# A change to a kernel

A Trainium2 kernel in raw Bass. Each change is traced through the code before it is run; then its result is given, and at the end why.

## The inputs

From the reference program:

~~~python
kernel_name = 'mk_xattn_ffn_d1_seqx_r2_6a9774'
~~~

The reference program's inputs, by name, type and shape:

~~~text
x: float32 [8, 512, 2048]
ctx_4096: float32 [8, 512, 2048]
L0_ffn_gate: float32 [8, 16]
L0_ffn_kernel: float32 [2048, 2048]
L0_ffn_bias: float32 [2048]
L0_ffn_lora_A: float32 [16, 32, 2048]
L0_ffn_lora_B: float32 [16, 2048, 32]
L0_ffn_lora_A_shared: float32 [32, 2048]
L0_ffn_lora_B_shared: float32 [2048, 32]
~~~

## The kernel

This version passes the check below. Parts that the changes do not touch are left out, as marked.

~~~python
from contextlib import ExitStack
import concourse.bass as bass
import numpy as np
from concourse import mybir
FP32 = mybir.dt.float32
FP16 = mybir.dt.float16
F32R = mybir.dt.float32r
U32 = mybir.dt.uint32
ALU = mybir.AluOpType
ACT = mybir.ActivationFunctionType
AXX = mybir.AxisListType.X
P = 128
B, L, D = 8, 512, 2048
TT = L // P
GC = 512
GPB = D // GC
NG = B * GPB
CT = GC // P
HALF = L // 2
TOPK = int(2 * np.log(L))
NT = B * TT
KT = D // P
NL, RANK = 16, 32
NLT = NL * RANK // P
EPS = 1e-5
NEG = float(np.float32(-3.0e38))
WSCALE = 2.0 ** 14
TSCALE = 2.0 ** 10
QSCALE = 2.0 ** 9
HSCALE = 1024.0
AXSCALE = 2.0 ** -21
ER, EI, OR, OI = range(4)
TURN = (2, 3, 0, 1)
# ... lines 34 to 51 left out
        return np.ascontiguousarray(a.reshape(2, P, 4, P).transpose(1, 0, 2, 3), dtype=dt)
    high = fwd_w.astype(np.float16).astype(np.float64)
    pair = np.stack([lay(high, np.float16), lay(fwd_w - high, np.float16)], axis=1)
    return lay(fwd, np.float32), pair, np.ascontiguousarray(inv, dtype=np.float32)
def ahead(b, g, k):
    c = (g + k) // GPB
    return (b + c if c else b), (g + k) % GPB
def piece(b, g, h):
    return 2 * GPB * b + 2 * g + h - GPB * B
def later(b, i):
    return not (isinstance(b, int) and b == 0 and i == 0)
def build(nc, x, ctx, gateT, w, bias, lora_a, lora_bT, lora_as, lora_bsT, fwd_tab, inv_tab, eye, rank_sel, nyq_mask, fwd_pair, out):
# ... lines 64 to 73 left out
    with ExitStack() as outer:
        def sb(name, shape, dt=FP32, where=outer):
            return where.enter_context(nc.sbuf_tensor(name, shape, dt))
        def sem(name, where=outer):
            return where.enter_context(nc.semaphore(name))
        ident = sb("ident", [P, P])
# ... lines 80 to 89 left out
        ps = outer.enter_context(nc.psum_tensor("ps", [P, 8, 512], FP32))
        mid = ExitStack()
        ft = sb("ft", [P, 2, 4, P], FP32, mid)
        fp = sb("fp", [P, 2, 2, 4, P], FP16, mid)
        it = sb("it", [P, 4, HALF], FP32, mid)
        nyq = sb("nyq", [P, 1], FP32, mid)
# ... lines 96 to 98 left out
        cgl = nc.alloc_sbuf_tensor_at("cgl", [P, 2, TT, GC], F32R, offset=cg_at)
# ... lines 100 to 113 left out
        with ExitStack() as st:
# ... lines 115 to 152 left out
            with nc.Block() as block:
# ... lines 154 to 203 left out
                def _(pe):
# ... lines 205 to 216 left out
                    for i in range(8):
                        if i >= 4:
                            pe.wait_ge(s_bt_out, i - 3)
                        for k in range(NLT):
                            last = nc.tensor.matmul(ps[:, 4 + i % 4, :],
# ... lines 222 to 226 left out
                def _(dve):
# ... lines 228 to 239 left out
                    for t in range(2 * TT):
                        dve.wait_ge(s_xs[t % TT], 16 * (t // TT + 1))
                        for c in range(TT):
                            last = nc.vector.bn_stats(bn[:, t, 6 * c:6 * c + 6], xs[:, t % TT, c * 512:(c + 1) * 512])
                        last.then_inc(s_xs_used, 1)
                    dve.wait_ge(s_xs_used, 2 * TT)
                    for t in range(2 * TT):
                        last = nc.vector.bn_aggr(mv[:, t, :], bn[:, t, :])
# ... lines 248 to 269 left out
                    for k, scale in enumerate((a_scale, b_scale)):
                        nc.vector.tensor_scalar(scale[:, :], rpow[:, k:k + 1], 16384.0, None, ALU.mult)
                    link(nc.vector.tensor_scalar(d_back[:, :], pow2[:, 0:1], pow2[:, 1:2], 1.0 / (16384.0 ** 2 * HSCALE * AXSCALE),
                                                 ALU.mult, ALU.mult))
        with ExitStack() as st:
            qa = sb("qa", [P, 2, GC], FP32, st)
# ... lines 276 to 281 stand in the diff
            spo = sb("spo", [P, 2, 2, 2, GC], FP32, st)
            mr = sb("mr", [P, 4, GC], FP32, st)
            mi = sb("mi", [P, 4, GC], FP32, st)
            mhr = sb("mhr", [P, 2, GC], FP32, st)
            mhi = sb("mhi", [P, 2, GC], FP32, st)
            cp = sb("cp", [P, 4, GC], FP32, st)
            op = sb("op", [P, 2, 4, GC], FP32, st)
            eo = sb("eo", [P, CT, L], FP32, st)
            cr = sb("cr", [P, CT, L], FP32, st)
            wd = sb("wd", [P, CT, L], FP32, st)
            wt = sb("wt", [P, 2, 4, GC], FP16, st)
            m16 = sb("m16", [P, CT, 16], FP32, st)
            m12 = sb("m12", [P, CT, TOPK], FP32, st)
            nmax = sb("nmax", [P, CT], FP32, st)
            zsum = sb("zsum", [P, CT], FP32, st)
            rz = sb("rz", [P, CT], FP32, st)
# ... lines 298 to 307 stand in the diff
            wcl = wc[:, :].bitcast(FP16)[:, 0:D // 2]
            s_xr = sem("s_xr", st)
            s_st = sem("s_st", st)
            s_xrow = sem("s_xrow", st)
            s_wc = sem("s_wc", st)
            s_wst = sem("s_wst", st)
            tab_hi = sem("tab_hi", st)
            tab_lo = sem("tab_lo", st)
# ... lines 316 to 321 left out
            q_hi = sem("q_hi", st)
            q_lo = sem("q_lo", st)
            q_spec = sem("q_spec", st)
# ... lines 325 to 331 stand in the diff
            corr_spec = sem("corr_spec", st)
            corr_out = sem("corr_out", st)
            own = sem("own", st)
# ... lines 335 to 340 left out
            w_scaled = sem("w_scaled", st)
            w_ready = sem("w_ready", st)
            wt_spec = sem("wt_spec", st)
            wt_hi = sem("wt_hi", st)
            wt_lo = sem("wt_lo", st)
            w_spec = sem("w_spec", st)
            oprod = sem("oprod", st)
# ... lines 348 to 350 left out
            out_spec = sem("out_spec", st)
            out_add = sem("out_add", st)
            row_used = sem("row_used", st)
            ve_ok = sem("ve_ok", st)
            rsn_ok = sem("rsn_ok", st)
            s_wx = sem("s_wx", st)
            wx_used = sem("wx_used", st)
            top_ok = sem("top_ok", st)
            topall_ok = sem("topall_ok", st)
# ... lines 360 to 369 stand in the diff
                    def load_row(b, g):
                        if later(b, g):
                            sp.wait_ge(u_sub, 2 * (GPB * b + g))
                        load_v_row(sp, b, g)
                    def load_query(b, g):
                        sp.wait_ge(q_spec, 4 * (GPB * b + g) - 4)
                        load_x(sp, b, g)
                    def load_context(b, g):
                        sp.wait_ge(a_spec, 4 * (GPB * b + g) - 4)
# ... lines 379 to 448 left out
                def _(pool):
                    def subtract_row(b, g):
                        m, k = GPB * b + g, g % 2
                        pool.wait_ge(s_c[k], 16 * (2 * b + g // 2 + 1))
                        pool.wait_ge(s_v, 16 * m + 16)
                        row = vrow[:, :].unsqueeze(1).broadcast_to([P, 2, GC])
                        for h in (1, 0):
                            nc.gpsimd.tensor_tensor(cg[:, k, 2 * h:2 * h + 2, :], cg[:, k, 2 * h:2 * h + 2, :], row, ALU.subtract).then_inc(u_sub, 1)
                    def rest_of_u(b, g):
                        m, k = GPB * b + g, g % 2
                        for i, h in enumerate((1, 0)):
                            pool.wait_ge(u_hi, 2 * m + i + 1)
                            nc.gpsimd.tensor_tensor(cgl[:, k, 2 * h:2 * h + 2, :], cg[:, k, 2 * h:2 * h + 2, :], uh[:, 2 * h:2 * h + 2, :],
                                                    ALU.subtract).then_inc(u_lo, 1)
# ... lines 463 to 482 left out
                    def out_sums(b, g):
# ... lines 484 to 486 left out
                        for h in range(2):
# ... lines 488 to 495 left out
                            nc.gpsimd.tensor_tensor(op[:, 0, i, :], mi[:, 0, :], mi[:, 1, :], ALU.subtract).then_inc(op_sum, 1)
                            if h == 0:
                                pool.wait_ge(oprod, 8 * n + 4)
                                nc.gpsimd.tensor_tensor(op[:, 1, r, :], mhr[:, 0, :], mhr[:, 1, :], ALU.add).then_inc(op_sum, 1)
                                nc.gpsimd.tensor_tensor(op[:, 1, i, :], mhi[:, 0, :], mhi[:, 1, :], ALU.subtract).then_inc(op_sum, 1)
                    def next_rows(b):
                        pool.wait_ge(ve_ok, b + 1)
                        pool.wait_ge(cols_ok, 2 * b + 2)
                        nc.gpsimd.tensor_tensor(rsn[:, :], ve1[:, :], half[:, :], ALU.pow).then_inc(rsn_ok, 1)
                        pool.wait_ge(rsn_ok, 2 * b + 1)
# ... lines 506 to 522 stand in the diff
                    rest_of_q(0, 0)
                    subtract_row(0, 1)
                    fold_q(0, 1)
                    rest_of_u(0, 1)
# ... lines 527 to 532 stand in the diff
                        for g in range(GPB):
                            step(b, g, True, True, True, True)
                    pool.wait_ge(top_ok, 1)
                    nc.gpsimd.partition_all_reduce(wtop[:, 1:2], wtop[:, 0:1], P, bass.bass_isa.ReduceOp.max).then_inc(topall_ok, 1)
                    with pool.Fori(B // 2, B - 2) as b:
# ... lines 538 to 544 left out
                def _(act):
                    def normalise(b, g):
                        k = g % 2
                        if g == 0 and later(b, g):
                            if not isinstance(b, int) or b > 1:
                                act.wait_ge(rsn_ok, 2 * b - 2)
                            nc.scalar.activation(rsb[:, :], rsn[:, :], ACT.Copy).then_inc(cols_ok, 1)
                            nc.scalar.activation(nbb[:, :], nbn[:, :], ACT.Copy).then_inc(cols_ok, 1)
                            act.wait_ge(cols_ok, 2 * b)
                        act.wait_ge(s_x[k], 16 * (2 * b + g // 2 + 1))
                        for t in range(TT):
                            nc.scalar.activation(xg[:, k, t, :], xg[:, k, t, :], ACT.Identity,
                                                 bias=nbb[:, t:t + 1], scale=rsb[:, t:t + 1]).then_inc(q_norm, 1)
                    def high_of_q(b, g):
# ... lines 559 to 561 left out
                        for h, src in enumerate((qa[:, :, :], xg[:, k, 0:2, :])):
                            act.wait_ge(q_fold, 2 * m + h + 1)
                            nc.scalar.activation(qh[:, 2 * h:2 * h + 2, :], src, ACT.Copy).then_inc(q_hi, 1)
                    def high_of_u(b, g):
                        m, k = GPB * b + g, g % 2
                        if later(b, g):
                            act.wait_ge(a_spec, 4 * m)
                        for i, h in enumerate((1, 0)):
                            act.wait_ge(u_sub, 2 * m + i + 1)
                            nc.scalar.activation(uh[:, 2 * h:2 * h + 2, :], cg[:, k, 2 * h:2 * h + 2, :], ACT.Copy).then_inc(u_hi, 1)
                    def turn_row(b, g):
# ... lines 573 to 607 stand in the diff
                        act.wait_ge(top12_ok, m + 1)
                        for j in range(CT):
# ... lines 610 to 627 stand in the diff
                            act.wait_ge(s_wst, 32 * m)
                        act.wait_ge(s_wc, 16 * m + 16)
                        nc.scalar.activation(wch[:, :], wc[:, :], ACT.Copy, scale=w_scale[:, 0:1]).then_inc(wch_ok, 1)
                    def sum_of_weights(b, g):
# ... lines 632 to 698 stand in the diff
                            for i, (tab, val) in enumerate(((0, 0), (1, 0), (0, 1))):
                                last = nc.tensor.matmul(ps[:, bank, :], fp[:, tab, k, kind, :], pair[val][:, 2 * part + k, :],
                                                        start=(k == 0 and i == 0), stop=(k == 1 and i == 2))
                        return last
                    def c_spectrum(b, g):
                        m, k = GPB * b + g, g % 2
                        pe.wait_ge(u_lo, 2 * m + 1)
# ... lines 706 to 771 stand in the diff
                        transpose_w(b, g)
                        if lead:
                            q_spectrum(*ahead(b, g, 1))
                        weight_spectra(b, g, lead)
                        if lead:
# ... lines 777 to 793 stand in the diff
                        for g in range(GPB):
                            step(b, g, True, True)
                    for g in range(GPB):
# ... lines 797 to 825 stand in the diff
                                                       op0=ALU.mult, op1=ALU.subtract).then_inc(wcl_ok, 1)
                    def weight_scales():
                        dve.sem_clear(own)
# ... lines 829 to 831 left out
                        nc.vector.tensor_scalar(wtop[:, 1:2], wtop[:, 1:2], 1e-30, None, ALU.max).then_inc(own, 1)
                        dve.wait_ge(own, 1)
                        nc.vector.tensor_scalar(wtop[:, 2:3].bitcast(U32), wtop[:, 1:2].bitcast(U32), 0x7F800000, None, ALU.bitwise_and).then_inc(own, 1)
                        dve.wait_ge(own, 2)
                        nc.vector.reciprocal(wtop[:, 3:4], wtop[:, 2:3]).then_inc(own, 1)
# ... lines 837 to 863 stand in the diff
                        dve.wait_ge(c_out, 4 * n + 4)
                        split = "p (a r) c -> p a r c"
                        for h in range(2):
                            if h == 0:
                                dve.wait_ge(cp_sum, 2 * n + (4 if lead else 2))
# ... lines 869 to 875 stand in the diff
                            else:
                                v_r, v_i, z_r, z_i = spo[:, k, :, :, :], spo[:, k, :, ::-1, :], spo[:, k, 1, :, :], spo[:, k, 1, ::-1, :]
                            nc.vector.tensor_tensor(mr[:, :, :].rearrange(split, a=2), wlh, v_r, ALU.mult).then_inc(oprod, 1)
                            if h == 1:
                                dve.wait_ge(op_sum, 6 * n + 2)
                            nc.vector.tensor_tensor(mi[:, :, :].rearrange(split, a=2), wlh, v_i, ALU.mult).then_inc(oprod, 1)
                            if h == 1:
                                dve.wait_ge(op_sum, 6 * n + 4)
                            nc.vector.tensor_tensor(mhr[:, :, :], wl, z_r, ALU.mult).then_inc(oprod, 1)
                            nc.vector.tensor_tensor(mhi[:, :, :], wl, z_i, ALU.mult).then_inc(oprod, 1)
                        dve.wait_ge(oprod, 8 * n + 7)
# ... lines 887 to 893 stand in the diff
                        nc.vector.tensor_tensor(cr[:, :, 0:HALF], eo[:, :, 0:HALF], eo[:, :, HALF:L], ALU.add).then_inc(own, 1)
                        nc.vector.tensor_tensor(cr[:, :, HALF:L], eo[:, :, 0:HALF], eo[:, :, HALF:L], ALU.subtract).then_inc(own, 1)
                        dve.wait_ge(own, 2)
                        for j in range(CT):
                            nc.vector.max(m16[:, j, 0:8], cr[:, j, :]).then_inc(own, 1)
# ... lines 899 to 906 stand in the diff
                        dve.wait_ge(own, 13)
                        nc.vector.memset(m16[:, :, TOPK:16], NEG).then_inc(own, 1)
                        dve.wait_ge(own, 14)
                        for j in range(CT):
                            nc.vector.match_replace(eo[:, j, :], m16[:, j, 8:16], eo[:, j, :], NEG).then_inc(top12_ok if j == 0 else own, 1)
                        dve.wait_ge(z_ok, 4 * m + 4)
                        if later(b, g):
                            dve.wait_ge(wt_spec, 4 * m)
                        nc.vector.reciprocal(rz[:, :], zsum[:, :]).then_inc(rz_ok, 1)
# ... lines 916 to 962 stand in the diff
            w_lo = sb("w_lo", [P, KT, D], FP16, st)
            a_f = sb("a_f", [P, 2, KT, RANK], FP32, st)
            a_hi = sb("a_hi", [P, KT, 2, RANK], FP16, st)
            a_lo = sb("a_lo", [P, KT, 2, RANK], FP16, st)
            xt = sb("xt", [P, 2, D], FP32, st)
            h = sb("h", [P, D], FP32, st)
            h_hi = sb("h_hi", [P, 2, KT, P], FP16, st)
            h_lo = sb("h_lo", [P, 2, KT, P], FP16, st)
            b_f = sb("b_f", [4 * RANK, D], FP32, st)
            b_hi = sb("b_hi", [4 * RANK, D], FP16, st)
# ... lines 973 to 994 left out
            ve_ok = sem("ve_ok", st)
# ... lines 996 to 1011 left out
            with nc.Block() as block:
# ... lines 1013 to 1038 left out
                    def step(b, t, more):
                        n = TT * b + t
                        sp.wait_ge(y_ok, 4 * n + 4)
                        sp.dma_start(out_t[b, :, t, :], xt[:, t % 2, :]).then_inc(s_out[t % 2], 16)
                        if more:
                            if t == 0 and not (isinstance(b, int) and b == B - 1):
                                sp.wait_ge(ab_lo, 2 * b + 2)
                                load_ab(b + 1)
                            sp.wait_ge(s_out[t % 2], 16 * (2 * b + t // 2 + 1))
                            load(*ahead(b, t, 2))
                            if t == TT - 2 and not (isinstance(b, int) and b == B - 1):
                                sp.wait_ge(vl_ok, TT * b + TT)
                                load_last(b + 1)
# ... lines 1052 to 1079 left out
                def _(act):
                    def normalise(b, t):
                        n, k = TT * b + t, t % 2
                        act.wait_ge(vl_ok, n + 1)
                        act.wait_ge(nb_ok, n + 1)
                        if later(b, t):
                            act.wait_ge(ht_spec, 4 * n)
                        nc.scalar.activation(h[:, :], xt[:, k, :], ACT.Identity, bias=nb2[:, 0:1], scale=rs2[:, 0:1]).then_inc(h_ok, 1)
# ... lines 1088 to 1101 left out
                    def high_of_ab(b):
# ... lines 1103 to 1105 left out
                        nc.scalar.activation(a_hi[:, :, :, :].rearrange("p k s r -> p s k r"), a_f[:, :, :, :], ACT.Copy,
                                             scale=a_scale[:, 0:1]).then_inc(ab_hi, 1)
# ... lines 1108 to 1110 left out
                    def step(b, t, more):
                        high_of_ax(b, t)
                        if more:
                            normalise(*ahead(b, t, 1))
                            if t == TT - 1:
                                high_of_ab(b + 1)
                            high_of_h(*ahead(b, t, 1))
# ... lines 1118 to 1129 left out
                def _(pe):
                    def transposes(b, t):
# ... lines 1132 to 1135 left out
                        for q in range(4):
                            for c in range(4):
                                i = 4 * q + c
                                last = nc.tensor.transpose(ps[:, 4 + q, c * P:(c + 1) * P], h[:, i * P:(i + 1) * P], ident[:, :])
# ... lines 1140 to 1177 left out
                    def step(b, t, more):
                        nxt = ahead(b, t, 1)
                        chunk(b, t, 0)
                        adapter_out(b, t)
                        chunk(b, t, 1)
                        if more:
                            transposes(*nxt)
                        chunk(b, t, 2)
                        chunk(b, t, 3)
                        if more:
                            adapter_in(*nxt)
# ... lines 1189 to 1317 left out
~~~

## The check

Each version is built for the chip and then run in the instruction-level simulator with its race detector on. The run must end, and the outputs must be finite and agree with the reference within bounds. A version can fail by a data race, a semaphore race, a deadlock, NaN or inf, wrong values, a read of memory that it has not written, or a refusal by the build. The simulator fills memory that was never written with NaN and refuses most reads of bytes that still belong to an earlier tile.

## Change 1, to the kernel above

~~~diff
--- before.py
+++ after.py
@@ -276,6 +276,8 @@
             qh = sb("qh", [P, 4, GC], FP16, st)
             fth = sb("fth", [P, 2, 4, P], F32R, st)
             ftl = sb("ftl", [P, 2, 4, P], F32R, st)
+            fnh = sb("fnh", [P, 2, 2, P], F32R, st)
+            fnl = sb("fnl", [P, 2, 2, P], F32R, st)
             uh = sb("uh", [P, 4, GC], F32R, st)
             xv = sb("xv", [P, TT, GC], FP32, st)
             spe = sb("spe", [P, 2, 2, 3, GC], FP32, st)
@@ -298,10 +300,11 @@
             xrow = sb("xrow", [P, D], FP32, st)
             wsum = sb("wsum", [P, KT], FP32, st)
             wtop = sb("wtop", [P, 4], FP32, st)
-            bn1 = sb("bn1", [P, TT * 6], FP32, st)
-            mv1 = sb("mv1", [P, TT, 2], FP32, st)
+            rsum = sb("rsum", [P, TT], FP32, st)
+            nm1 = sb("nm1", [P, TT], FP32, st)
+            ssq = sb("ssq", [P, TT], FP32, st)
+            eps1 = sb("eps1", [P, 1], FP32, st)
             ve1 = sb("ve1", [P, TT], FP32, st)
-            nm1 = sb("nm1", [P, TT], FP32, st)
             wc = sb("wc", [P, D // 2], FP32, st)
             wch = sb("wch", [P, D // 2], FP16, st)
             ql = [xg[:, k, 2:4, :].rearrange("p t c -> p (t c)").bitcast(FP16).rearrange("p (t c) -> p t c", c=GC) for k in range(2)]
@@ -325,7 +328,10 @@
             c_spec = sem("c_spec", st)
             a_spec = sem("a_spec", st)
             c_out = sem("c_out", st)
-            v_add = sem("v_add", st)
+            v_out = sem("v_out", st)
+            row_sum = sem("row_sum", st)
+            row_mean = sem("row_mean", st)
+            eps_ok = sem("eps_ok", st)
             cprod = sem("cprod", st)
             cp_sum = sem("cp_sum", st)
             cp_turn = sem("cp_turn", st)
@@ -360,10 +366,6 @@
             scale_ok = sem("scale_ok", st)
             wch_ok = sem("wch_ok", st)
             wcl_ok = sem("wcl_ok", st)
-            def near(g):
-                return 4 * (g % 2)
-            def far_side(g):
-                return 4 - 4 * (g % 2)
             with nc.Block() as block:
                 @block.sync
                 def _(sp):
@@ -506,17 +508,19 @@
                         nc.gpsimd.tensor_tensor(nbn[:, :], nm1[:, :], rsn[:, :], ALU.mult).then_inc(rsn_ok, 1)
                     def step(b, g, more, lead, far, rows):
                         if more:
-                            rest_of_u(*ahead(b, g, 2))
                             fold_q(*ahead(b, g, 2))
                         if lead:
                             corr_sums(*ahead(b, g, 1))
                         out_sums(b, g)
+                        if far:
+                            subtract_row(*ahead(b, g, 3))
                         if rows and g == GPB - 1:
                             next_rows(b)
                         if more:
                             rest_of_q(*ahead(b, g, 2))
                         if far:
-                            subtract_row(*ahead(b, g, 3))
+                            rest_of_u(*ahead(b, g, 3))
+                    nc.gpsimd.memset(eps1[:, :], EPS * QSCALE ** -2).then_inc(eps_ok, 1)
                     subtract_row(0, 0)
                     fold_q(0, 0)
                     rest_of_u(0, 0)
@@ -527,6 +531,7 @@
                     corr_sums(0, 0)
                     rest_of_q(0, 1)
                     subtract_row(0, 2)
+                    rest_of_u(0, 2)
                     for g in range(GPB):
                         step(0, g, True, True, True, True)
                     with pool.Fori(1, B // 2) as b:
@@ -573,35 +578,32 @@
                         m = GPB * b + g
                         act.wait_ge(cp_sum, 2 * m + 2)
                         nc.scalar.activation(cp[0:1, EI, :], cp[0:1, EI, :], ACT.Copy, scale=-1.0).then_inc(cp_turn, 1)
-                    def store_c(b, g, kept):
-                        m, k, bank = GPB * b + g, g % 2, near(g)
-                        if kept:
-                            act.wait_ge(oprod, 8 * m - 8)
-                        act.wait_ge(c_spec, 4 * m + 1)
-                        nc.scalar.activation(spe[:, k, 1, 0::2, :], ps[:, bank + ER, :].unsqueeze(1).broadcast_to([P, 2, GC]),
-                                             ACT.Copy).then_inc(c_out, 1)
-                        act.wait_ge(c_spec, 4 * m + 2)
-                        nc.scalar.activation(spe[:, k, 1, 1, :], ps[:, bank + EI, :], ACT.Copy, scale=nyq[:, 0:1]).then_inc(c_out, 1)
-                        act.wait_ge(c_out, 4 * m + 1)
-                        nc.scalar.activation(spe[0:1, k, 1, 2, :], ps[0:1, bank + EI, :], ACT.Copy).then_inc(c_out, 1)
-                        act.wait_ge(c_spec, 4 * m + 4)
-                        nc.scalar.activation(spo[:, k, 1, :, :], ps[:, bank + OR:bank + OI + 1, :], ACT.Copy).then_inc(c_out, 1)
+                    def store_spectrum(b, g, which):
+                        m, k = GPB * b + g, g % 2
+                        spec, kept = ((a_spec, v_out), (c_spec, c_out))[which]
+                        act.wait_ge(spec, 4 * m + 1)
+                        nc.scalar.activation(spe[:, k, which, 0::2, :], ps[:, ER, :].unsqueeze(1).broadcast_to([P, 2, GC]),
+                                             ACT.Copy).then_inc(kept, 1)
+                        act.wait_ge(spec, 4 * m + 2)
+                        nc.scalar.activation(spe[:, k, which, 1, :], ps[:, EI, :], ACT.Copy, scale=nyq[:, 0:1]).then_inc(kept, 1)
+                        act.wait_ge(kept, 4 * m + 1)
+                        nc.scalar.activation(spe[0:1, k, which, 2, :], ps[0:1, EI, :], ACT.Copy).then_inc(kept, 1)
+                        act.wait_ge(spec, 4 * m + 4)
+                        nc.scalar.activation(spo[:, k, which, :, :], ps[:, OR:OI + 1, :], ACT.Copy, scale=(-1.0, 1.0)[which]).then_inc(kept, 1)
                     def corr_to_sbuf(b, g):
                         m = GPB * b + g
                         if later(b, g):
                             act.wait_ge(w_ready, 4 * m)
                         for j in range(CT):
                             act.wait_ge(corr_spec, 4 * m + j + 1)
-                            nc.scalar.activation(eo[:, j, :], ps[:, far_side(g) + j, :], ACT.Copy).then_inc(corr_out, 1)
-                    def exponentials(b, g, mixed):
-                        m, bank = GPB * b + g, near(g)
+                            nc.scalar.activation(eo[:, j, :], ps[:, j, :], ACT.Copy).then_inc(corr_out, 1)
+                    def exponentials(b, g):
+                        m = GPB * b + g
                         act.wait_ge(max_ok, m + 1)
                         nc.scalar.activation(nmax[:, :], m16[:, :, 0], ACT.Copy, scale=-1.0 / (QSCALE * TSCALE)).then_inc(nmax_ok, 1)
-                        if mixed:
-                            act.wait_ge(v_add, 4 * m + 8)
                         act.wait_ge(nmax_ok, m + 1)
                         for j in range(CT):
-                            nc.scalar.activation(ps[:, bank + j, :], cr[:, j, :], ACT.Exp, bias=nmax[:, j:j + 1],
+                            nc.scalar.activation(ps[:, j, :], cr[:, j, :], ACT.Exp, bias=nmax[:, j:j + 1],
                                                  scale=1.0 / (QSCALE * TSCALE)).then_inc(exp_ok, 1)
                     def sums_of_top(b, g):
                         m = GPB * b + g
@@ -610,18 +612,18 @@
                             nc.scalar.activation(m12[:, j, :], m16[:, j, 0:TOPK], ACT.Exp, bias=nmax[:, j:j + 1],
                                                  scale=1.0 / (QSCALE * TSCALE), accum_out=zsum[:, j:j + 1]).then_inc(z_ok, 1)
                     def divide_w(b, g):
-                        m, bank = GPB * b + g, near(g)
+                        m = GPB * b + g
                         act.wait_ge(rz_ok, m + 1)
                         for j in range(CT):
                             act.wait_ge(exp_ok, 4 * m + j + 1)
-                            nc.scalar.activation(ps[:, bank + j, :], ps[:, bank + j, :], ACT.Copy, scale=rz[:, j:j + 1]).then_inc(w_scaled, 1)
+                            nc.scalar.activation(ps[:, j, :], ps[:, j, :], ACT.Copy, scale=rz[:, j:j + 1]).then_inc(w_scaled, 1)
                     def transposed_out(b, g):
                         n = GPB * b + g
                         if later(b, g):
                             act.wait_ge(w_spec, 8 * n)
                         for k in range(4):
                             act.wait_ge(wt_spec, 4 * n + k + 1)
-                            nc.scalar.activation(wt[:, 0, k, :], ps[:, near(g) + k, :], ACT.Copy, scale=WSCALE).then_inc(wt_hi, 1)
+                            nc.scalar.activation(wt[:, 0, k, :], ps[:, k, :], ACT.Copy, scale=WSCALE).then_inc(wt_hi, 1)
                     def weights_high(b, g, h):
                         m = piece(b, g, h)
                         if not (isinstance(m, int) and m == 0):
@@ -632,67 +634,97 @@
                         n = GPB * b + g
                         act.wait_ge(s_wx, 16 * n + 16)
                         nc.scalar.activation(xrow[:, :], xrow[:, :], ACT.Abs, accum_out=wsum[:, bass.ds(n, 1)]).then_inc(wx_used, 1)
-                    def step(b, g, more, lead, far, convert):
+                    def row_statistics(b, g):
+                        n = GPB * b + g
+                        if g == 0 and later(b, g):
+                            act.wait_ge(rsn_ok, 2 * b)
+                        act.wait_ge(s_xrow, 16 * n + 16)
+                        nc.scalar.activation(xrow[:, :], xrow[:, :], ACT.Copy, accum_out=rsum[:, g:g + 1]).then_inc(row_sum, 1)
+                        act.wait_ge(row_sum, n + 1)
+                        nc.scalar.activation(nm1[:, g:g + 1], rsum[:, g:g + 1], ACT.Copy, scale=-1.0 / D).then_inc(row_mean, 1)
+                        act.wait_ge(row_mean, n + 1)
+                        nc.scalar.activation(xrow[:, :], xrow[:, :], ACT.Square, bias=nm1[:, g:g + 1], accum_out=ssq[:, g:g + 1]).then_inc(row_used, 1)
+                        if g == GPB - 1:
+                            act.wait_ge(row_used, n + 1)
+                            nc.scalar.activation(ve1[:, :], ssq[:, :], ACT.Identity, bias=eps1[:, 0:1], scale=QSCALE ** -2 / D).then_inc(ve_ok, 1)
+                    def step(b, g, more, lead, far, rows, convert):
                         n = GPB * b + g
                         transposed_out(b, g)
                         if convert:
                             weights_high(b, g, 0)
                         if more:
                             high_of_q(*ahead(b, g, 2))
+                        if rows:
+                            row_statistics(b, g)
                         if lead:
                             turn_row(*ahead(b, g, 1))
+                        if far:
+                            normalise(*ahead(b, g, 3))
+                        if lead:
                             corr_to_sbuf(*ahead(b, g, 1))
                         if more:
-                            store_c(*ahead(b, g, 2), True)
+                            act.wait_ge(oprod, 8 * n + 8)
+                            store_spectrum(*ahead(b, g, 2), 1)
+                            store_spectrum(*ahead(b, g, 2), 0)
+                        if far:
+                            high_of_u(*ahead(b, g, 3))
+                        if lead:
+                            exponentials(*ahead(b, g, 1))
+                            sums_of_top(*ahead(b, g, 1))
+                            divide_w(*ahead(b, g, 1))
                         if convert:
                             weights_high(b, g, 1)
                         else:
                             sum_of_weights(b, g)
-                        if far:
-                            normalise(*ahead(b, g, 3))
-                        if lead:
-                            exponentials(*ahead(b, g, 1), more)
-                            sums_of_top(*ahead(b, g, 1))
-                            divide_w(*ahead(b, g, 1))
-                        if far:
-                            high_of_u(*ahead(b, g, 3))
+                    act.wait_ge(eps_ok, 1)
                     act.wait_ge(s_tabs, 64)
                     nc.scalar.activation(fth[:, :, :, :], ft[:, :, :, :], ACT.Copy).then_inc(tab_hi, 1)
+                    nc.scalar.activation(fnh[:, :, :, :], ft[:, :, OR:OI + 1, :], ACT.Copy, scale=-1.0).then_inc(tab_hi, 1)
+                    act.wait_ge(tab_lo, 1)
+                    nc.scalar.activation(fnl[:, :, :, :], ftl[:, :, OR:OI + 1, :], ACT.Copy, scale=-1.0).then_inc(tab_hi, 1)
                     normalise(0, 0)
                     high_of_u(0, 0)
                     high_of_q(0, 0)
                     normalise(0, 1)
-                    store_c(0, 0, False)
+                    store_spectrum(0, 0, 1)
+                    store_spectrum(0, 0, 0)
                     high_of_u(0, 1)
                     high_of_q(0, 1)
                     turn_row(0, 0)
                     corr_to_sbuf(0, 0)
-                    store_c(0, 1, False)
+                    store_spectrum(0, 1, 1)
+                    store_spectrum(0, 1, 0)
                     normalise(0, 2)
-                    exponentials(0, 0, True)
+                    high_of_u(0, 2)
+                    exponentials(0, 0)
                     sums_of_top(0, 0)
                     divide_w(0, 0)
-                    high_of_u(0, 2)
-                    for g in range(GPB):
-                        step(0, g, True, True, True, False)
+                    for g in range(GPB):
+                        step(0, g, True, True, True, True, False)
                     with act.Fori(1, B // 2) as b:
                         for g in range(GPB):
-                            step(b, g, True, True, True, False)
+                            step(b, g, True, True, True, True, False)
                     act.wait_ge(scale_ok, 1)
                     for g in range(GPB):
-                        step(B // 2, g, True, True, True, True)
-                    with act.Fori(B // 2 + 1, B - 1) as b:
-                        for g in range(GPB):
-                            step(b, g, True, True, True, True)
-                    for g in range(GPB):
-                        step(B - 1, g, g + 2 < GPB, g + 1 < GPB, g + 3 < GPB, True)
+                        step(B // 2, g, True, True, True, True, True)
+                    for g in range(GPB):
+                        step(B - 3, g, True, True, True, True, True)
+                    for g in range(GPB):
+                        step(B - 2, g, True, True, True, False, True)
+                    for g in range(GPB):
+                        step(B - 1, g, g + 2 < GPB, g + 1 < GPB, g + 3 < GPB, False, True)
                 @block.tensor
                 def _(pe):
-                    def forward_u(bank, kind, k, part):
+                    def forward_u(kind, k, part, fresh):
                         for r in range(2):
                             row = 2 * part + r
-                            for i, (tab, val) in enumerate(((fth, uh[:, row, :]), (ftl, uh[:, row, :]), (fth, cgl[:, k, row, :]))):
-                                last = nc.tensor.matmul(ps[:, bank, :], tab[:, r, kind, :], val, start=(r == 0 and i == 0), stop=(r == 1 and i == 2))
+                            if fresh or kind < OR:
+                                high, rest = fth[:, r, kind, :], ftl[:, r, kind, :]
+                            else:
+                                high, rest = fnh[:, r, kind - OR, :], fnl[:, r, kind - OR, :]
+                            for i, (tab, val) in enumerate(((high, uh[:, row, :]), (rest, uh[:, row, :]), (high, cgl[:, k, row, :]))):
+                                last = nc.tensor.matmul(ps[:, kind, :], tab, val, start=(fresh and r == 0 and i == 0),
+                                                        stop=(r == 1 and i == 2), skip_group_check=not fresh)
                         return last
                     def forward_pair(bank, kind, pair, part):
                         for k in range(2):
@@ -706,66 +738,59 @@
                         for i in range(4):
                             if later(b, g):
                                 pe.wait_ge(corr_out, 4 * m - 3 + i)
-                            forward_u(near(g) + i, i, k, 1).then_inc(c_spec, 1)
-                    def a_spectrum(b, g):
+                            forward_u(i, k, 1, True).then_inc(c_spec, 1)
+                    def v_spectrum(b, g):
                         m, k = GPB * b + g, g % 2
                         pe.wait_ge(u_lo, 2 * m + 2)
-                        if later(b, g) and later(b, g - 1):
-                            pe.wait_ge(oprod, 8 * m - 8)
-                        elif later(b, g):
-                            pe.wait_ge(cprod, 4)
                         for i in range(4):
-                            forward_u(far_side(g) + i, i, k, 0).then_inc(a_spec, 1)
+                            pe.wait_ge(c_out, 4 * m + (1, 3, 4, 4)[i])
+                            forward_u(i, k, 0, False).then_inc(a_spec, 1)
                     def q_spectrum(b, g):
                         m, k = GPB * b + g, g % 2
                         pe.wait_ge(q_lo, 2 * m + 2)
-                        if not (later(b, g) and later(b, g - 1)):
-                            pe.wait_ge(c_out, 4 * m + 4)
+                        if later(b, g) and not later(b, g - 1):
+                            pe.wait_ge(cprod, 4)
                         for i in range(4):
                             if later(b, g) and later(b, g - 1):
                                 pe.wait_ge(out_add, 4 * m - 7 + i)
-                            forward_pair(near(g) + i, i, (qh, ql[k]), i // 2).then_inc(q_spec, 1)
+                            forward_pair(4 + i, i, (qh, ql[k]), i // 2).then_inc(q_spec, 1)
                     def transpose_w(b, g):
                         n = GPB * b + g
                         pe.wait_ge(w_ready, 4 * n + 4)
                         for k in range(4):
                             for j in range(CT):
-                                last = nc.tensor.transpose(ps[:, near(g) + k, j * P:(j + 1) * P], wd[:, j, k * P:(k + 1) * P], ident[:, :])
+                                last = nc.tensor.transpose(ps[:, k, j * P:(j + 1) * P], wd[:, j, k * P:(k + 1) * P], ident[:, :])
                             last.then_inc(wt_spec, 1)
                     def weight_spectra(b, g, lead):
                         n = GPB * b + g
                         pe.wait_ge(wt_lo, 4 * n + 4)
                         for i in range(4):
-                            forward_pair(near(g) + i, (ER, EI)[i % 2], (wt[:, 0], wt[:, 1]), i // 2).then_inc(w_spec, 1)
+                            forward_pair(i, (ER, EI)[i % 2], (wt[:, 0], wt[:, 1]), i // 2).then_inc(w_spec, 1)
                         if lead:
                             pe.wait_ge(cprod, 4 * n + 8)
                         for i in range(4):
-                            forward_pair(far_side(g) + i, (OR, OI)[i % 2], (wt[:, 0], wt[:, 1]), i // 2).then_inc(w_spec, 1)
+                            forward_pair(4 + i, (OR, OI)[i % 2], (wt[:, 0], wt[:, 1]), i // 2).then_inc(w_spec, 1)
                     def correlation(b, g):
                         m = GPB * b + g
                         pe.wait_ge(cp_turn, m + 1)
                         if later(b, g):
                             pe.wait_ge(oprod, 8 * m - 4)
                         else:
-                            pe.wait_ge(v_add, 4)
+                            pe.wait_ge(v_out, 4)
                         for j in range(CT):
                             for h in range(2):
                                 for i in range(2):
                                     s = 2 * h + i
-                                    last = nc.tensor.matmul(ps[:, far_side(g) + j, h * HALF:(h + 1) * HALF], cp[:, s, j * P:(j + 1) * P],
+                                    last = nc.tensor.matmul(ps[:, j, h * HALF:(h + 1) * HALF], cp[:, s, j * P:(j + 1) * P],
                                                             it[:, s, :], start=(i == 0), stop=(i == 1))
                             last.then_inc(corr_spec, 1)
-                    def output(b, g, more, lead):
+                    def output(b, g):
                         n = GPB * b + g
                         pe.wait_ge(hi_sum, 2 * n + 2)
-                        if lead and not more:
-                            pe.wait_ge(corr_out, 4 * n + 8)
                         for t in TURN:
-                            if more:
-                                pe.wait_ge(c_out, 4 * n + 8 + (1, 3, 4, 4)[TURN[t]])
                             pe.wait_ge(op_sum, 6 * n + (4 if t > 1 else 6))
                             for s in range(4):
-                                last = nc.tensor.matmul(ps[:, near(g) + TURN[t], :], it[:, s, (t % 2) * P:(t % 2 + 1) * P], op[:, t // 2, s, :],
+                                last = nc.tensor.matmul(ps[:, 4 + TURN[t], :], it[:, s, (t % 2) * P:(t % 2 + 1) * P], op[:, t // 2, s, :],
                                                         start=(s == 0), stop=(s == 3))
                             last.then_inc(out_spec, 1)
                     def step(b, g, more, lead):
@@ -777,17 +802,17 @@
                             correlation(*ahead(b, g, 1))
                         if more:
                             c_spectrum(*ahead(b, g, 2))
-                            a_spectrum(*ahead(b, g, 2))
-                        output(b, g, more, lead)
+                            v_spectrum(*ahead(b, g, 2))
+                        output(b, g)
                     pe.wait_ge(s_tabs, 64)
-                    pe.wait_ge(tab_hi, 1)
+                    pe.wait_ge(tab_hi, 3)
                     pe.wait_ge(tab_lo, 1)
                     c_spectrum(0, 0)
-                    a_spectrum(0, 0)
+                    v_spectrum(0, 0)
                     q_spectrum(0, 0)
                     correlation(0, 0)
                     c_spectrum(0, 1)
-                    a_spectrum(0, 1)
+                    v_spectrum(0, 1)
                     for g in range(GPB):
                         step(0, g, True, True)
                     with pe.Fori(1, B - 1) as b:
@@ -797,29 +822,17 @@
                         step(B - 1, g, g + 2 < GPB, g + 1 < GPB)
                 @block.vector
                 def _(dve):
-                    def mix_v(b, g):
-                        m, k, bank = GPB * b + g, g % 2, far_side(g)
-                        dve.wait_ge(c_out, 4 * m + 4)
-                        dve.wait_ge(a_spec, 4 * m + 4)
-                        nc.vector.tensor_tensor(spe[:, k, 0, 0::2, :], ps[:, bank + ER, :].unsqueeze(1).broadcast_to([P, 2, GC]),
-                                                spe[:, k, 1, 0::2, :], ALU.add).then_inc(v_add, 1)
-                        nc.vector.scalar_tensor_tensor(out=spe[:, k, 0, 1, :], in0=ps[:, bank + EI, :], scalar=nyq[:, 0:1],
-                                                       in1=spe[:, k, 1, 1, :], op0=ALU.mult, op1=ALU.add).then_inc(v_add, 1)
-                        nc.vector.tensor_tensor(spo[:, k, 0, :, :], ps[:, bank + OR:bank + OI + 1, :], spo[:, k, 1, :, :],
-                                                ALU.subtract).then_inc(v_add, 1)
-                        dve.wait_ge(v_add, 4 * m + 1)
-                        nc.vector.tensor_tensor(spe[0:1, k, 0, 2, :], ps[0:1, bank + EI, :], spe[0:1, k, 1, 2, :], ALU.add).then_inc(v_add, 1)
                     def corr_products(b, g):
-                        m, k, bank = GPB * b + g, g % 2, near(g)
+                        m, k = GPB * b + g, g % 2
                         if later(b, g) and later(b, g - 1):
                             dve.wait_ge(op_sum, 6 * m - 6)
-                        dve.wait_ge(v_add, 4 * m + 4)
+                        dve.wait_ge(v_out, 4 * m + 4)
                         dve.wait_ge(q_spec, 4 * m + 2)
-                        nc.vector.tensor_tensor(mr[:, 0:2, :], ps[:, bank:bank + 2, :], spe[:, k, 0, 0:2, :], ALU.mult).then_inc(cprod, 1)
-                        nc.vector.tensor_tensor(mi[:, 0:2, :], ps[:, bank:bank + 2, :], spe[:, k, 0, 1:3, :], ALU.mult).then_inc(cprod, 1)
+                        nc.vector.tensor_tensor(mr[:, 0:2, :], ps[:, 4:6, :], spe[:, k, 0, 0:2, :], ALU.mult).then_inc(cprod, 1)
+                        nc.vector.tensor_tensor(mi[:, 0:2, :], ps[:, 4:6, :], spe[:, k, 0, 1:3, :], ALU.mult).then_inc(cprod, 1)
                         dve.wait_ge(q_spec, 4 * m + 4)
-                        nc.vector.tensor_tensor(mr[:, 2:4, :], ps[:, bank + 2:bank + 4, :], spo[:, k, 0, :, :], ALU.mult).then_inc(cprod, 1)
-                        nc.vector.tensor_tensor(mi[:, 2:4, :], ps[:, bank + 2:bank + 4, :], spo[:, k, 0, ::-1, :], ALU.mult).then_inc(cprod, 1)
+                        nc.vector.tensor_tensor(mr[:, 2:4, :], ps[:, 6:8, :], spo[:, k, 0, :, :], ALU.mult).then_inc(cprod, 1)
+                        nc.vector.tensor_tensor(mi[:, 2:4, :], ps[:, 6:8, :], spo[:, k, 0, ::-1, :], ALU.mult).then_inc(cprod, 1)
                     def weights_rest(b, g, h):
                         dve.wait_ge(wch_ok, piece(b, g, h) + 1)
                         nc.vector.scalar_tensor_tensor(out=wcl, in0=wc[:, :], scalar=w_scale[:, 0:1], in1=wch[:, :],
@@ -837,27 +850,13 @@
                         nc.vector.tensor_scalar(w_back[:, :], wtop[:, 2:3], 1.0 / (16384.0 * HSCALE), None, ALU.mult)
                         dve.wait_ge(own, 3)
                         nc.vector.tensor_scalar(w_scale[:, :], wtop[:, 3:4], 16384.0, None, ALU.mult).then_inc(scale_ok, 1)
-                    def row_statistics(b, g):
-                        n = GPB * b + g
-                        dve.sem_clear(own)
-                        dve.wait_ge(s_xrow, 16 * n + 16)
-                        for c in range(4):
-                            nc.vector.bn_stats(bn1[:, 6 * c:6 * c + 6], xrow[:, c * 512:(c + 1) * 512]).then_inc(own, 1)
-                        dve.wait_ge(own, 4)
-                        nc.vector.bn_aggr(mv1[:, g, :], bn1[:, :]).then_inc(row_used, 1)
-                        if g == GPB - 1:
-                            dve.wait_ge(row_used, n + 1)
-                            if later(b, 0):
-                                dve.wait_ge(rsn_ok, 2 * b)
-                            nc.vector.tensor_scalar(nm1[:, :], mv1[:, :, 0], -1.0, None, ALU.mult)
-                            nc.vector.tensor_scalar(ve1[:, :], mv1[:, :, 1], EPS, QSCALE ** -2, ALU.add, ALU.mult).then_inc(ve_ok, 1)
                     def w_rest(b, g):
                         n = GPB * b + g
                         if later(b, g):
                             dve.wait_ge(w_spec, 8 * n)
                         for k in range(4):
                             dve.wait_ge(wt_hi, 4 * n + k + 1)
-                            nc.vector.scalar_tensor_tensor(out=wt[:, 1, k, :], in0=ps[:, near(g) + k, :], scalar=WSCALE, in1=wt[:, 0, k, :],
+                            nc.vector.scalar_tensor_tensor(out=wt[:, 1, k, :], in0=ps[:, k, :], scalar=WSCALE, in1=wt[:, 0, k, :],
                                                            op0=ALU.mult, op1=ALU.subtract).then_inc(wt_lo, 1)
                     def out_products(b, g, lead):
                         n, k = GPB * b + g, g % 2
@@ -869,7 +868,7 @@
                             else:
                                 dve.wait_ge(op_sum, 6 * n + 1)
                             dve.wait_ge(w_spec, 8 * n + 4 * h + 4)
-                            bank = far_side(g) if h else near(g)
+                            bank = 4 * h
                             wl, wlh = ps[:, bank:bank + 2, :], ps[:, bank:bank + 4, :].rearrange(split, a=2)
                             if h == 0:
                                 v_r, v_i, z_r, z_i = spe[:, k, :, 0:2, :], spe[:, k, :, 1:3, :], spe[:, k, 1, 0:2, :], spe[:, k, 1, 1:3, :]
@@ -887,7 +886,7 @@
                         nc.vector.tensor_tensor(op[:, 1, OR, :], mhr[:, 0, :], mhr[:, 1, :], ALU.add).then_inc(hi_sum, 1)
                         dve.wait_ge(oprod, 8 * n + 8)
                         nc.vector.tensor_tensor(op[:, 1, OI, :], mhi[:, 0, :], mhi[:, 1, :], ALU.subtract).then_inc(hi_sum, 1)
-                    def top_lags(b, g, nxt):
+                    def top_lags(b, g):
                         m = GPB * b + g
                         dve.sem_clear(own)
                         dve.wait_ge(corr_out, 4 * m + 4)
@@ -899,8 +898,6 @@
                         for j in range(CT):
                             dve.wait_ge(own, 6 if j == 0 else j + 3)
                             nc.vector.match_replace(eo[:, j, :], m16[:, j, 0:8], cr[:, j, :], NEG).then_inc(max_ok if j == 0 else own, 1)
-                        if nxt:
-                            mix_v(*nxt)
                         for i, j in enumerate((1, 2, 3, 0)):
                             dve.wait_ge(own, min(7 + i, 9))
                             nc.vector.max(m16[:, j, 8:16], eo[:, j, :]).then_inc(own, 1)
@@ -916,47 +913,42 @@
                         for j in range(CT):
                             dve.wait_ge(own, max(15, 14 + j))
                             dve.wait_ge(w_scaled, 4 * m + j + 1)
-                            nc.vector.scalar_tensor_tensor(out=wd[:, j, :], in0=eo[:, j, :], scalar=NEG, in1=ps[:, near(g) + j, :],
+                            nc.vector.scalar_tensor_tensor(out=wd[:, j, :], in0=eo[:, j, :], scalar=NEG, in1=ps[:, j, :],
                                                            op0=ALU.is_le, op1=ALU.mult).then_inc(w_ready, 1)
                     def add_output(b, g):
                         n = GPB * b + g
                         dve.wait_ge(s_xr, 16 * n + 16)
                         for i, t in enumerate(TURN):
                             dve.wait_ge(out_spec, 4 * n + i + 1)
-                            nc.vector.scalar_tensor_tensor(out=xv[:, t, :], in0=ps[:, near(g) + i, :], scalar=1.0 / (WSCALE * TSCALE),
+                            nc.vector.scalar_tensor_tensor(out=xv[:, t, :], in0=ps[:, i, :], scalar=1.0 / (WSCALE * TSCALE),
                                                            in1=xv[:, t, :], op0=ALU.mult, op1=ALU.add).then_inc(out_add, 1)
-                    def step(b, g, more, lead, rows, convert):
+                    def step(b, g, lead, convert):
                         w_rest(b, g)
                         if lead:
                             corr_products(*ahead(b, g, 1))
-                        if rows:
-                            row_statistics(b, g)
                         if convert:
                             weights_rest(b, g, 0)
                         out_products(b, g, lead)
                         if lead:
-                            top_lags(*ahead(b, g, 1), ahead(b, g, 2) if more else None)
+                            top_lags(*ahead(b, g, 1))
                         add_output(b, g)
                         if convert:
                             weights_rest(b, g, 1)
                     dve.wait_ge(tab_hi, 1)
                     nc.vector.tensor_tensor(ftl[:, :, :, :], ft[:, :, :, :], fth[:, :, :, :], ALU.subtract).then_inc(tab_lo, 1)
-                    mix_v(0, 0)
                     corr_products(0, 0)
-                    top_lags(0, 0, (0, 1))
-                    for g in range(GPB):
-                        step(0, g, True, True, True, False)
+                    top_lags(0, 0)
+                    for g in range(GPB):
+                        step(0, g, True, False)
                     with dve.Fori(1, B // 2) as b:
                         for g in range(GPB):
-                            step(b, g, True, True, True, False)
+                            step(b, g, True, False)
                     weight_scales()
-                    with dve.Fori(B // 2, B - 2) as b:
+                    with dve.Fori(B // 2, B - 1) as b:
                         for g in range(GPB):
-                            step(b, g, True, True, True, True)
-                    for g in range(GPB):
-                        step(B - 2, g, True, True, False, True)
-                    for g in range(GPB):
-                        step(B - 1, g, g + 2 < GPB, g + 1 < GPB, False, True)
+                            step(b, g, True, True)
+                    for g in range(GPB):
+                        step(B - 1, g, g + 1 < GPB, True)
         mid.close()
         with ExitStack() as st:
             w_hi = sb("w_hi", [P, KT, D], FP16, st)
~~~

### Trace

1. The hunks in order.
 - Buffers: adds `fnh`, `fnl`, `rsum`, `ssq`, `eps1`; drops `bn1`, `mv1`; `nm1` moves.
 - Semaphores: `v_add` becomes `v_out`; adds `row_sum`, `row_mean`, `eps_ok`.
 - `near` and `far_side` are deleted.
 - Pool: `subtract_row` and `rest_of_u` move to g+3 inside the step; `memset(eps1)`; an extra `rest_of_u(0, 2)`.
 - ACT: `store_spectrum` for both c and v on banks 0-3; `corr_to_sbuf`, `exponentials`, `divide_w`, `transposed_out` use banks 0-3; row statistics arrive; the step order and loops change.
 - PE: `forward_u` accumulates v onto c in banks 0-3; q goes to 4-7; transposes to 0-3; weight spectra to 0-3 and 4-7; correlation to 0-3; output to 4-7.
 - DVE: `mix_v` and `row_statistics` are gone; products read 4-7; `out_products` uses `bank = 4 * h`; `w_rest`, `wd` and `add_output` read banks 0-3; loops change.

2. Tables. Is `fnl` built from written bytes? ACT issues `fth` (tab_hi 1), then `fnh` (2), then waits `tab_lo` 1, which DVE raises after writing `ftl` behind `dve.wait_ge(tab_hi, 1)`, then `fnl` (3). PE waits `tab_hi` 3 and `tab_lo` 1. All increments of `tab_hi` come from ACT, a strict FIFO. `ft[:, :, OR:OI + 1, :]` is [P,2,2,P], the shape of `fnh`. This is covered.

3. Accumulation in banks 0-3. `c_spectrum` opens each bank with `start`, and `v_spectrum` uses `start=False`. The Trainium skill's PSUM page says a matmul without first_mm adds where the bit is set, and engine reads do not alter the bits. Even kinds become c + a. Odd kinds become c - a through `fnh`/`fnl`, and the store scales by -1.0, giving a - c, as the old `ALU.subtract` did. Before bank ER changes PE waits `c_out` 4m+1; for EI 4m+3 (both EI reads); for OR and OI 4m+4. Values and ordering agree.

4. Reuse of banks 0-3. `c_spectrum(m)` waits `corr_out` 4m-3+i, so the correlation of m-1 has left bank i. `correlation(m)` waits `oprod` 8m-4, so the h=0 products of m-1 have read 0-3. Has v of m been stored before the correlation lands there? `cp_turn` m+1 depends on `cp_sum`, on `cprod`, and `corr_products` waits `v_out` 4m+4. So yes. `exponentials(m)` writes bank j after ACT itself issued the v store of m+1; that store waited `a_spec` 4(m+1)+4. For ACT after ACT in PSUM the queue is FIFO and the exp waits `nmax_ok`, which ACT itself raises after that store, so the wait covers the store. `wd` reads bank j after `w_scaled`.

5. Reuse of banks 4-7. `q_spectrum(m)` waits `out_add` 4m-7+i = 4(m-2)+1+i, intended to say that the output of m-2 has been taken from bank 4+i; for m=1 `cprod` 4 protects q of 0. The h=1 weight spectra wait `cprod` 4n+8. `output(n)` waits `hi_sum` 2n+2, whose last increment follows `oprod` 8n+8, so banks 4-7 are free for the output.

6. Who reads what `output` wrote? PE writes `ps[:, 4 + TURN[t], :]` for t in (2,3,0,1): TURN[2]=0, TURN[3]=1, TURN[0]=2, TURN[1]=3, so banks 4,5,6,7 in that order. `add_output` has i=0..3 with t=2,3,0,1, waits `out_spec` 4n+i+1, and reads `ps[:, i, :]`: banks 0,1,2,3. Before the change both sides used `near(g)`; now the writer is at 4 and the reader at 0. Nothing copies 4-7 to 0-3. So the reader takes whatever is in 0-3.

7. What is in 0-3 then, for n=0? On DVE, `top_lags(0, 1)` comes before `add_output(0, 0)` and ends after `w_scaled` 8, so banks 0-3 hold the scaled exponentials of m=1. `xv` gets those times 1/(WSCALE*TSCALE) rather than the attention output. Finite, but not the result.

8. Is that read ordered against the next writer of 0-3? PE finishes `output(0, 0)` and enters `transpose_w(0, 1)`: `pe.wait_ge(w_ready, 4 * n + 4)` with n=1 is 8. The eighth `w_ready` comes from the last `wd` instruction in `top_lags(0, 1)`, before `add_output(0, 0)` in DVE order. PE then transposes into `ps[:, 0, ...]`. No PE wait before it names `out_add`; the only printed one is in `q_spectrum`, which stands after `transpose_w` and for m=2 waits 1+i. DVE's wait on `out_spec` 1..4 only puts the reads after the output matmuls. So DVE reading bank 0 and PE writing bank 0 are unordered. If PE has already finished the output when `w_ready` reaches 8, both engines start on bank 0 together. The same pair stands in banks 1-3. The PSUM page calls TensorE write with VectorE read on one bank × quadrant a collision.

9. Could a path through ACT order them? `transposed_out(0, 1)` waits `wt_spec`, which is after the transposes. `out_add` may be used in unprinted lines of the sync engine for the store; PE waits in `transpose_w` are printed in full, and `w_ready` is raised only by DVE earlier. No path exists. A middle trip, n=9, is alike: `w_ready` 44 is raised before `add_output` of 9. In the last step n=31 there is no later transpose, so only the wrong values remain.

10. Is there an earlier stall? ACT step 0: `corr_to_sbuf(1)` needs PE `correlation(1)` (`oprod` 4), then `oprod` 8 needs `w_spec` 8, which PE issues before the correlation. `high_of_u(3)` waits `a_spec` 12, i.e. `v_spectrum(2)`, which needs `u_lo` 6 from the prologue `rest_of_u(0, 2)`, and `c_out` 12 from ACT's preceding `store_spectrum`. Pool's `subtract_row(3)` follows `out_sums(0)`, and `rest_of_u(3)` follows `rest_of_q(2)`, whose inputs precede them on ACT. No cycle appears in the printed lines.

11. Row statistics. `eps1` is written before ACT's `eps_ok` wait. `nm1` is read after `row_mean`, `ssq` after `row_used`. Overwriting `nm1` in the next sequence waits `rsn_ok` 2b. `normalise` at ahead 3 with g=1 waits `rsn_ok` 2(b+1)-2 = 2b, raised by `next_rows(b-1)`. The loads of `xrow` are in unprinted lines, where `row_used` keeps its count of one per row.

12. Weighing. The mismatch in `add_output` (banks 0-3 against 4-7) is certain to corrupt the values, but those are judged at the end. The same misread creates, already between step 0 and step 1, a VectorE read of banks 0-3 that nothing orders with PE's next transposes into them. The race detector should meet that first. If it did not, wrong values would be the result.

Verdict before the run: it fails with a data race (chance of passing: 2 in 100).

### Result

The version failed with a data race.

~~~text
PsumBankConflict: PSUM bank conflict (core 0): PE WRITE(ps) and the earlier DVE READ(ps) both use PSUM bank 0, partitions 0-31, and nothing orders them: the earlier instruction is DVE instruction #134 and engine PE is only synchronized with DVE instructions through #133.
Prior Instruction I-7073 : DVE TensorScalarPtr wait:S[out_spec]>=1 out=[dt.float32@xv_set+1024:[[2048, 128], [1, 512]]] in=[dt.float32@ps_set:[[4096, 128], [1, 512]], 0.00000005960464477539063, dt.float32@xv_set+1024:[[2048, 128], [1, 512]]] op0=AluOpType.mult reverse0=False op1=AluOpType.add reverse1=False apply_transpose=False is_tensor_scalar_addr=False is_scalar_tensor_tensor=True is_tensor_tensor_scan=False negate_second_output=False  update:S[out_add]++1
Current Instruction I-4776 :  PE Matmult wait:S[w_ready]>=8 out=[dt.float32@ps_set:[[4096, 128], [1, 128]]] in=[dt.float32@ident_set:[[128, 128], [1, 128]], dt.float32@wd_set:[[2048, 128], [1, 128]]] start_tensor_calc=True stop_tensor_calc=True is_transpose=True tile_size=(128, 128) tile_position=(0, 0) 
~~~

## Trying a fix

Steps 6 to 8 found this. DVE instruction #134 is `add_output` reading `ps[:, i, :]`, bank 0, behind `out_spec` 1; the PE transpose at `w_ready` 8 is `transpose_w(0, 1)`. `output` fills banks 4-7 in order, so the reader must take bank `4 + i`.

~~~diff
--- before.py
+++ after.py
@@ -921,5 +921,5 @@
                         for i, t in enumerate(TURN):
                             dve.wait_ge(out_spec, 4 * n + i + 1)
-                            nc.vector.scalar_tensor_tensor(out=xv[:, t, :], in0=ps[:, i, :], scalar=1.0 / (WSCALE * TSCALE),
+                            nc.vector.scalar_tensor_tensor(out=xv[:, t, :], in0=ps[:, 4 + i, :], scalar=1.0 / (WSCALE * TSCALE),
                                                            in1=xv[:, t, :], op0=ALU.mult, op1=ALU.add).then_inc(out_add, 1)
                     def step(b, g, lead, convert):
~~~

Reads of banks 4-7 now match `out_spec`, and `q_spectrum` waits `out_add` 4m-7+i before it refills bank 4+i. In the last step, where no `q_spectrum` stands, `wt_lo` follows the previous `add_output` in DVE order. Banks 0-3 keep their own waits. No count or space changes. The remaining risk is a second fault in the accumulated v spectra, the new row statistics or the left-out load order, which the first message could hide. Chance of passing: 88 in 100.

The patched version passed the check.

The run confirms the one-line patch under the checker, with the values, the moved stores and the statistics passing together; no hunk was tested alone, and the patched version was not run on a chip. The patch cures the fault: it adds no wait and gives up no part of the change. No other printed line needs mending, since `q_spectrum` already holds the banks now read.

## Why change 1 failed

The deciding rule is that two engines sharing a bank × quadrant must be ordered. It stands on the Trainium skill's PSUM page.

Before the change, writer and reader both used `near(g)`. The transposes of the next g went to the other four banks, and the `out_add` wait in `q_spectrum` held the reuse.

A chip is harmed too. Even without overlap `xv` would receive bytes that are not the output product, and overlapping accesses raise `PSUM_COLLISION`, and the colliding reads mostly get wrong data by that page.

The trace in hindsight. Steps 6 and 8 decided it and hold: the first on the mismatched banks, the second on the missing order. Step 9's middle trip also recounts: the racing transposes after n=9 are those of n=10, which wait 4·10+4 = 44. Step 1 is false in one point: `subtract_row` already worked at g+3 and only its place in the step moves, while `rest_of_u` alone goes from g+2 to g+3. Steps 9, 10 and 11 leave unprinted lines open. The message settles step 9's doubt for the first pair, and the patched version shows that the checker meets no stall or statistics fault. Step 7's account of banks 0-3 holds only as long as the transposes of step 8 have not reached the bank being read; after that the bank holds transposed weights. The failing version was not run to its outputs, so the wrong values of steps 6 and 7 were never shown by a run; the patched version is without that mismatch.

To carry over. When a change reassigns PSUM banks, pair each writer's bank expression with its reader's, and check that the next writer of the bank actually read is ordered after that read, by its own wait or through a chain of others.
